# A change to a kernel

A Trainium2 kernel in Tile. Each change is traced through the code before it is run; then its result is given, and at the end why.

## The kernel

This version passes the check below. Parts that the changes do not touch are left out, as marked.

~~~python
import math
from contextlib import ExitStack
import concourse.bass as bass
import concourse.tile as tile
from concourse import mybir
from concourse._compat import with_exitstack
from concourse.bass import ds, ts
from concourse.masks import make_identity
F32 = mybir.dt.float32
I32 = mybir.dt.int32
AF = mybir.ActivationFunctionType
ALU = mybir.AluOpType
AX = mybir.AxisListType
PSUM = bass.MemoryType.PSUM
P = 128
NH = 16
DH = 8
EPS = 1e-5
PATH = [(3, 0), (3, 1), (0, 1), (0, 2), (1, 2), (3, 2)]
PAIR_AT = [1, 2, 6, 7, 11, 12]
BORDERS = {(0, 0): (1, 1), (0, 1): (0, 0), (1, 0): (3, 3), (1, 1): (2, 0), (2, 1): (4, 2)}
@with_exitstack
# ... lines 23 to 42 left out
):
    nc = tc.nc
    B, L, D = x.shape
    M, C = ctx_768.shape[1:]
    R, _, E = Wg.shape
    F = W1.shape[2]
    NF = F // P
    BB = 4
    NB = B // BB
    TB = BB * L
# ... lines 53 to 61 left out
        def __getattr__(self, name):
            f = getattr(nc.gpsimd, name)
            return lambda *a, **kw: tc.keep_in_program_order(f(*a, **kw))
    gp = Pinned()
    const = ctx.enter_context(tc.tile_pool(name="const", bufs=1))
    keep = ctx.enter_context(tc.tile_pool(name="keep", bufs=1))
    work = ctx.enter_context(tc.tile_pool(name="work", bufs=2))
    small = ctx.enter_context(tc.tile_pool(name="small", bufs=3))
    p_m = ctx.enter_context(tc.tile_pool(name="p_m", bufs=2, space=PSUM))
    scope = ExitStack()
    p_tr = scope.enter_context(tc.tile_pool(name="p_tr", bufs=2, space=PSUM))
    p_sc = scope.enter_context(tc.tile_pool(name="p_sc", bufs=2, space=PSUM))
    def banks2(name):
        return p_sc.tile([P, 2, 512], F32, tag="sc", name=name)
    def bank_tr(name):
        return p_tr.tile([P, 512], F32, tag="tr", name=name)
    def bank(name):
        return p_m.tile([P, 512], F32, tag="m", name=name)
    x_sb = keep.tile([P, B, D], F32, name="x_sb")
    ctx_sb = keep.tile([M, B, C], F32, name="ctx_sb")
    wkv_n = const.tile([P, 2, C], F32, name="wkv_n")
    wq_n = const.tile([D, D], F32, name="wq_n")
    cols_n = const.tile([E * NF, P], F32, name="cols_n")
    bqc = const.tile([P, 1], F32, name="bqc")
    wkT = const.tile([C + 1, D], F32, name="wkT")
    wvT = const.tile([C + 1, D], F32, name="wvT")
    nc.scalar.dma_start(wkv_n, Wkv.rearrange("(t p) c -> p t c", p=P))
    wg_sb = const.tile([D, R, E], F32, name="wg_sb")
# ... lines 90 to 94 left out
    ident = const.tile([P, P], F32, name="ident")
# ... lines 96 to 108 left out
    NROW = R * E + 2
    row_n = const.tile([1, NROW], F32, name="row_n")
# ... lines 111 to 115 left out
    bo_row = const.tile([1, D], F32, name="bo_row")
    nc.sync.dma_start(bo_row, bo.rearrange("(o d) -> o d", o=1))
    wo_n = const.tile([D, D], F32, name="wo_n")
    nc.sync.dma_start(wo_n, Wo)
    blk = const.tile([P, 2 * D], F32, name="blk")
    zero = const.tile([P, P], F32, name="zero")
    nc.vector.memset(zero, 0.0)
    ones = const.tile([1, P], F32, name="ones")
    nc.vector.memset(ones, 1.0)
    half = const.tile([P, BB], F32, name="half")
    nc.vector.memset(half, -0.5)
    HG = 4
    NG = NH // HG
    GW = HG * DH
    hmask = const.tile([P, HG], F32, name="hmask")
    NHALF = 2
    NT = B // NHALF
    NP = len(PATH)
    CW, ID, RW = 2 * D, 2 * D + E, 2 * D + 8
    rows = [keep.tile([P, NT, RW], F32, name=f"rows{i}") for i in range(NHALF)]
    hot = [keep.tile([P, P], F32, name=f"hot{i}") for i in range(NHALF)]
    GR = 32
    NR = P // GR
    cws = [keep.tile([P, P], F32, name=f"cws{i}") for i in range(NHALF)]
    def row(b, lo, n):
        return rows[b // NT][:, b % NT, lo : lo + n]
    akeep = ctx.enter_context(tc.tile_pool(name="akeep", bufs=1))
    MP = P // 2
    MR = M - MP
    HR = NH // 2
    HP = HG // 2
    vm = [akeep.tile([P, BB, HP * (D + 2 * DH)], F32, name=f"vm{i}") for i in range(2)]
    vr = [akeep.tile([HR * MR, BB, D], F32, name=f"vr{i}") for i in range(2)]
    nc.vector.memset(vm[0], 0.0)
    CT = 2 * MP + HR * MR
    ctxT = [akeep.tile([C + 1, BB, CT], F32, name=f"ctxT{i}") for i in range(2)]
    ctx0 = akeep.tile([C + 1, BB, M], F32, name="ctx0")
    gp.memset(ctx0[C : C + 1, :, :], 1.0)
    one = akeep.tile([P, HP, GW], F32, name="one")
# ... lines 155 to 158 left out
    one_r = akeep.tile([HR * MR, D], F32, name="one_r")
    def fill_left():
        gp.memset(one_r, 1.0)
        for base, sign in ((0, 1), (MR - 1, -1)):
            gp.affine_select(
                out=one_r, in_=one_r, compare_op=ALU.is_ge, fill=0.0, base=base,
                pattern=[[0, 2], [-sign * MR, HR], [0, DH]], channel_multiplier=sign,
            )
    wg_rows = const.tile([P, R, E, D], F32, name="wg_rows")
    W_2, W_B, WW = F, F + NF * D, F + NF * D + NF
    wall = const.tile([P, E, WW], F32, name="wall")
    dram = ctx.enter_context(tc.tile_pool(name="dram", bufs=1, space=bass.MemoryType.DRAM))
    wg_turned = dram.tile([R * E, D], F32, name="wg_turned")
    def load_experts():
        nc.sync.dma_start(wall[:, :, 0:W_2], W1.rearrange("e d f -> d e f"))
        for e in range(E):
            nc.sync.dma_start(
                wall[:, e, W_2:W_B].rearrange("p (c d) -> p c d", d=D),
                W2[e].rearrange("(c p) d -> p c d", p=P),
            )
        for g in range(NR):
            for t in range(2):
                at = g * GR + t * E
                nc.sync.dma_start(blk[at : at + E, ts(t, D)], b2)
    class Norm:
        def __init__(self, n, tag):
            self.mv = small.tile([P, n, 2], F32, tag=f"mv{tag}", name=f"mv{tag}")
            self.rstd = small.tile([P, n], F32, tag=f"rstd{tag}", name=f"rstd{tag}")
            self.n = n
        def stats(self, i, row):
            st = small.tile([P, 6], F32, tag="st", name="st")
            nc.vector.bn_stats(st, row)
            nc.vector.bn_aggr(self.mv[:, i, :], st)
        def scale(self):
            nc.vector.tensor_scalar(self.rstd, self.mv[:, :, 1], EPS, None, ALU.add)
            gp.tensor_tensor(self.rstd, self.rstd, half[:, 0 : self.n], ALU.pow)
        def apply(self, i, dst, row, eng):
            eng.tensor_scalar(
                dst, row, self.mv[:, i, 0:1], self.rstd[:, i : i + 1], ALU.subtract, ALU.mult
            )
    awork = ctx.enter_context(tc.tile_pool(name="awork", bufs=2))
    class SumNorm(Norm):
        def stats(self, i, row):
            mean, sq = self.mv[:, i, 0:1], self.mv[:, i, 1:2]
            junk = awork.tile([P, D], F32, tag="summed", name="summed")
            nc.scalar.activation(junk, row, AF.Identity, scale=1.0 / D, accum_out=mean)
            junk = awork.tile([P, D], F32, tag="summed", name="summed")
            nc.scalar.activation(junk, row, AF.Square, bias=mean, scale=-1.0, accum_out=sq)
        def scale(self):
            gp.tensor_scalar(self.rstd, self.mv[:, :, 1], 1.0 / D, EPS, ALU.mult, ALU.add)
            gp.tensor_tensor(self.rstd, self.rstd, half[:, 0 : self.n], ALU.pow)
    def mm(*args, **kw):
        nc.tensor.matmul(*args, **kw)
    def tp(*args):
        nc.tensor.transpose(*args)
    rows_b = const.tile([P, NROW], F32, name="rows_b")
    bo_b = const.tile([P, D], F32, name="bo_b")
    woT = const.tile([D, D], F32, name="woT")
    tg = const.tile([P, 2], F32, name="tg")
    NX = 6
    NPT = NP * NT
    NK = NPT + NP + 2 * NX
    num_p = const.tile([P, NT], I32, name="num_p")
    num = const.tile([P, NT], F32, name="num")
    edge = const.tile([P, 2, NT], F32, name="edge")
    tie = const.tile([P, E, E], F32, name="tie")
    steps_e = const.tile([P, 2, NP], F32, name="steps_e")
    below = const.tile([P, P], F32, name="below")
    ones_pp = const.tile([P, P], F32, name="ones_pp")
    before = const.tile([P, NK], F32, name="before")
    def routing_constants():
# ... lines 230 to 236 left out
        num_i = const.tile([P, NT], I32, name="num_i")
        g.iota(num_i, pattern=[[1, NT]], base=0, channel_multiplier=0)
        g.tensor_copy(num, num_i)
        edge_i = const.tile([P, 2, NT], I32, name="edge_i")
# ... lines 241 to 260 left out
        keys = const.tile([P, P], F32, name="keys")
        k3 = keys.rearrange("p (c t) -> p c t", t=NT)
        for at in range(E * E):
# ... lines 264 to 270 left out
        cols_k = const.tile([P, NK], F32, name="cols_k")
# ... lines 272 to 285 left out
        key_p = const.tile([P, 1], F32, name="key_p")
        nc.vector.tensor_reduce(key_p, keys, AX.X, ALU.add)
        nc.vector.tensor_scalar(before, cols_k, key_p, None, ALU.is_gt)
    curp = ctx.enter_context(tc.tile_pool(name="curp", bufs=2))
    sorted_rows = [dram.tile([NT * P, RW], F32, name=f"sorted{i}") for i in range(NHALF)]
    GATE_1, GATE_2 = 5, 10
    lgs, plans, loads = {}, {}, {}
    def after(ins, other, why):
        tc.add_manual_dep(
            ins.ins, other.ins.name,
            mybir.DependencyInfo(mybir.DependencyClass.Sync, mybir.DependencyReason.DATA),
            reason=why,
        )
    def advance(steps, n=None):
        while n is None or n > 0:
            try:
                next(steps)
            except StopIteration:
                return
            if n is not None:
                n -= 1
    def turn_rows(h, g, dst):
        ps = bank("ps_c")
        for j in range(BB):
            tp(ps[:, ts(j, P)], rows[h][:, g * BB + j, 0:D], ident)
        nc.scalar.copy(dst, ps)
    def turn_logits(h, g):
        gT = curp.tile([D, TB], F32, tag="gT", name="gT")
        turn_rows(h, g, gT)
        return gT
    def logits(r, gT):
        ps = bank("ps_lg")
        for j in range(BB):
            mm(ps[:, ts(j, E)], gT[:, ts(j, P)], wg_sb[:, r, :], start=True, stop=True)
        return ps
    def add_bg(h, r, g, ps):
        if g == 0:
            lgs[h] = small.tile([P, NT, E], F32, tag="lg", name="lg")
        nc.vector.tensor_tensor(
            lgs[h][:, ts(g, BB), :],
            ps[:, : BB * E].rearrange("p (t e) -> p t e", e=E),
            rows_b[:, ts(r, E)].unsqueeze(1).to_broadcast([P, BB, E]),
            ALU.add,
        )
    prods = {}
    def multiply(h, r, t, behind=None):
        prods[h, t] = work.tile([P, E, D], F32, tag="lp", name="lp", bufs=4)
        ins = gp.tensor_tensor(
            prods[h, t], rows[h][:, t, 0:D].unsqueeze(1).to_broadcast([P, E, D]), wg_rows[:, r],
            ALU.mult,
        )
        if behind is not None:
            after(ins, behind, "one tile for each piece of work")
    def sum_up(h, t):
        if h not in lgs:
            lgs[h] = small.tile([P, NT, E], F32, tag="lg", name="lg")
        nc.vector.tensor_reduce(lgs[h][:, t, :], prods.pop((h, t)), AX.X, ALU.add)
    def add_bg_all(h, r):
        nc.vector.tensor_tensor(
            lgs[h], lgs[h], rows_b[:, ts(r, E)].unsqueeze(1).to_broadcast([P, NT, E]), ALU.add
        )
    def gate(h, eng=nc.vector):
        lg = lgs.pop(h)
        n = NT
        d = small.tile([P, n, E, E], F32, tag="d", name="d")
# ... lines 351 to 360 left out
        top = small.tile([P, n, E], F32, tag="rank", name="rank")
# ... lines 362 to 373 left out
        mx = small.tile([P, n, 1], F32, tag="gmx", name="gmx")
# ... lines 375 to 378 left out
        dm = small.tile([P, n, E], F32, tag="dm", name="dm")
        nc.vector.tensor_tensor(dm, top, lg, ALU.mult)
        yield
        d2 = small.tile([P, n, 1], F32, tag="d2", name="d2")
# ... lines 383 to 392 left out
    def count(h):
        ps = bank("ps_n")
        mm(ps[:, :P], hot[h], ones_pp, start=True, stop=True)
        cnt = small.tile([P, P], F32, tag="cnt", name="cnt")
        nc.scalar.copy(cnt, ps[:, :P])
        return cnt
    def pairs_of(tile):
        return tile[:, NT:].rearrange("p (i n) -> p i n", i=3)[:, :, 0 : 2 * NT]
    def route(h, cnt):
        ps = bank("ps_pos")
        mm(ps[:, :NK], cnt, before, start=True, stop=False)
        mm(
            ps[:, :NPT].rearrange("p (i n) -> p i n", i=3), below, pairs_of(hot[h]),
            start=False, stop=True,
        )
        return ps
    def places(h, ps):
        pm = small.tile([P, NP, NT], F32, tag="pm", name="pm")
# ... lines 411 to 416 left out
        pos = small.tile([P, NT], F32, tag="pos", name="pos")
        nc.vector.tensor_reduce(pos, pm.rearrange("p c t -> p t c"), AX.X, ALU.add)
        pos_i = small.tile([P, NT], I32, tag="pos_i", name="pos_i")
        nc.vector.tensor_scalar(pos_i, pos, 4.0, None, ALU.mult)
        start = small.tile([P, NP + 2 * NX], F32, tag="start", name="start")
        nc.vector.tensor_copy(start, ps[:, NPT:NK])
        return pos_i, start
    def scatter(h, pos_i, t, done, behind):
        ins = nc.gpsimd.indirect_dma_start(
            out=sorted_rows[h],
            out_offset=bass.IndirectOffsetOnAxis(ap=pos_i[:, t : t + 1], axis=0),
            in_=rows[h][:, t, :],
            in_offset=None,
        )
        for other in done:
            tc.declare_no_dep(ins.ins, other.ins.name, reason="rows of their own")
        for ld in loads.get(h, []):
            after(ins, ld, "the rows before were loaded")
        if behind is not None:
            after(ins, behind, "one store for each piece of work")
        done.append(ins)
    def load(h, done):
        loads[h] = []
        for g in range(NT // BB):
            ins = nc.sync.dma_start(
                rows[h][:, ts(g, BB), :],
                sorted_rows[h].rearrange("(t p) w -> p t w", p=P)[:, ts(g, BB), :],
            )
            for st in done:
                after(ins, st, "all rows were stored")
            loads[h].append(ins)
    def plan(h, start):
        v = nc.vector
        n_e = 2 * NT
        nums = small.tile([P, n_e + NX], F32, tag="nums", name="nums")
        z = small.tile([P, NT, NP], F32, tag="z", name="z")
# ... lines 453 to 457 left out
        z2 = small.tile([P, NT, 2, NP], F32, tag="z2", name="z2")
# ... lines 459 to 467 left out
        y = small.tile([P, NX, NT - 1], F32, tag="y", name="y")
# ... lines 469 to 475 left out
        nums_i = small.tile([1, n_e + NX], I32, tag="nums_i", name="nums_i")
        v.tensor_copy(nums_i, nums[0:1, :])
        yield
        act = small.tile([P, 2, NX], F32, tag="act", name="act")
# ... lines 480 to 485 left out
        sel = small.tile([P, n_e, E], F32, tag="sel", name="sel")
# ... lines 487 to 491 left out
        selx = small.tile([P, NX, NT], F32, tag="selx", name="selx")
# ... lines 493 to 502 left out
    def take(h):
        return curp.tile([D, NT * P], F32, tag="curT", name="curT")
    def turn_half(h, g, c):
        turn_rows(h, g, c[:, ts(g, TB)])
    def turn_weights2(h):
        ps = bank("ps_cw")
        tp(ps[:, :P], cws[h], ident)
        cwT = curp.tile([P, P], F32, tag="cwT", name="cwT")
        nc.scalar.copy(cwT, ps[:, :P])
        return cwT
    def biases(cwT):
        pss = []
        for g, ps in enumerate((
            p_h.tile([P, 512], F32, tag="h", name="ps_bh"),
            p_y.tile([P, 512], F32, tag="y", name="ps_by"),
            bank("ps_b2"),
            bank("ps_b2"),
        )):
            at = slice(g * GR, (g + 1) * GR)
            mm(ps[:, : 2 * D], cwT[at, :], blk[at, :], start=True, stop=True)
            pss.append(ps)
        return pss
    def add_biases(h, g, pss):
        at = rows[h][:, ts(g, 2), 0:D]
        nc.vector.tensor_tensor(
            at, at, pss[g][:, : 2 * D].rearrange("p (t d) -> p t d", d=D), ALU.add
        )
    def keep_weights(h):
        nc.vector.tensor_copy(
            cws[h].rearrange("p (g c) -> p g c", c=GR)[:, :, 0 : 2 * E]
            .rearrange("p g (t e) -> p g t e", e=E),
            rows[h][:, :, CW:ID].rearrange("p (g t) e -> p g t e", t=2),
        )
    def piece_weights(h, sel, selx):
        cw = rows[h][:, :, CW:ID]
        w = small.tile([P, NT, 2, E], F32, tag="pw", name="pw")
# ... lines 539 to 542 left out
        pw = small.tile([P, 2 * NT], F32, tag="pws", name="pws")
        nc.vector.tensor_reduce(pw, w.rearrange("p t k e -> p (t k) e"), AX.X, ALU.add)
        wx = small.tile([P, 3, 2, NT], F32, tag="pwx", name="pwx")
# ... lines 546 to 550 left out
        pwx = small.tile([P, NX], F32, tag="pwxs", name="pwxs")
        nc.vector.tensor_reduce(pwx, wx.rearrange("p i j t -> p (i j) t"), AX.X, ALU.add)
        return pw, pwx
    def warm(n):
        ps = banks2("ps_warm")
        for _ in range(n):
            mm(ps[:, 0, :P], zero, zero, start=True, stop=True)
    junk = const.tile([1, 1], F32, name="junk")
    nc.scalar.copy(junk, zero[0:1, 0:1])
    wqT = const.tile([D, D], F32, name="wqT")
    def warm_tr(n):
        ps = bank_tr("ps_warm")
        for _ in range(n):
            mm(ps[:, :P], zero, zero, start=True, stop=True)
    def turn_wkv():
        ps = bank("ps_wkv")
        for t in range(2):
            tp(ps[:C, ts(t, P)], wkv_n[:, t, :], ident)
        for t, w in ((0, wkT), (1, wvT)):
            nc.vector.tensor_copy(
                w[0:C, :].rearrange("c (h d) -> c h d", d=DH),
                ps[:C, : 2 * D].rearrange("c (h t d) -> c t h d", t=2, d=DH)[:, t],
            )
    def turn_wq():
        ps = bank_tr("ps_wq")
        tp(ps[:, :P], wq_n, ident)
        nc.scalar.copy(wqT, ps[:, :P])
    kT = akeep.tile([D, B, M], F32, name="kT")
    qT = [akeep.tile([D, TB], F32, name=f"qT{i}") for i in range(NB)]
    norms = {}
    def norm_of(table, kind, b, n):
        norm = kind(n, f"{n}{kind.__name__[0]}")
        for j in range(n):
            table[b + j] = norm, j
    def stats_x(b):
        norm, j = norms[b]
        norm.stats(j, x_sb[:, b, :])
    def norm_x(b, eng):
        norm, j = norms[b]
        norm.apply(j, row(b, 0, D), x_sb[:, b, :], eng)
    def turn_ctx(i):
        ps = bank("ps_ct")
        for j in range(BB):
            tp(ps[:C, ts(j, M)], ctx_sb[:, i * BB + j, :], ident[:M, :M])
        if i == 0:
            nc.scalar.copy(ctx0[0:C, :, :].rearrange("c b m -> c (b m)"), ps[:C, : BB * M])
        else:
            spread_ctx(
                ctxT[i % 2][0:C, :, :], ps[:C, : BB * M].rearrange("c (b m) -> c b m", m=M)
            )
    def spread_ctx(dst, src):
        for lo, n, m0, m1 in ((0, 2, 0, MP), (2 * MP, HR, MP, M)):
            nc.scalar.copy(
                dst[:, :, lo : lo + n * (m1 - m0)].rearrange("c b (n m) -> c b n m", n=n),
                src[:, :, m0:m1].unsqueeze(2).to_broadcast([src.shape[0], BB, n, m1 - m0]),
            )
    def keys(i):
        ps = bank("ps_k")
        mm(
            ps[:, : BB * M].rearrange("d (b m) -> d b m", m=M), wkT,
            ctxT[i % 2][:, :, MP : MP + M] if i else ctx0, start=True, stop=True,
        )
        nc.scalar.copy(kT[:, ts(i, BB), :].rearrange("d b m -> d (b m)"), ps[:, : BB * M])
    xnTs = {}
    def turn_x(i, lo=0, hi=BB):
        ps = bank("ps_xt")
        for j in range(lo, hi):
            tp(ps[:, ts(j, P)], row(i * BB + j, 0, D), ident)
        at = slice(lo * P, hi * P)
        xnTs[i] = awork.tile([P, TB], F32, tag="xnT", name="xnT")
        nc.scalar.copy(xnTs[i][:, at], ps[:, at])
    def queries(i, lo=0, hi=BB):
        ps = bank("ps_q")
        at = slice(lo * P, hi * P)
        mm(ps[:, at], wqT, xnTs.pop(i)[:, at], start=True, stop=True)
        nc.scalar.activation(qT[i][:, at], ps[:, at], AF.Identity, bias=bqc)
    pss_v = {}
    def values(i, done=True):
        ps = pss_v[i] = bank("ps_v")
        for j in range(BB):
            mm(ps[:, ts(j, D)], ctxT[i % 2][:, j, 0 : 2 * MP], wvT, start=True, stop=True)
        if done:
            for j in range(BB):
                values_done(i, j, nc.scalar.copy)
    def values_done(i, j, copy):
        for k in range(2):
            copy(
                vm[i % 2][ts(k, MP), j, :]
                .rearrange("m (j n) -> m j n", j=HP)[:, :, k * DH : k * DH + D]
                .rearrange("m j (g n) -> m j g n", g=NG)[:, :, :, 0:DH],
                pss_v[i][ts(k, MP), ts(j, D)]
                .rearrange("m (g j k d) -> m k j g d", g=NG, j=HP, k=2)[:, k],
            )
    def values_left(i):
        ps = bank("ps_vr")
        for j in range(BB):
            mm(
                ps[: HR * MR, ts(j, D)], ctxT[i % 2][:, j, 2 * MP : CT], wvT,
                start=True, stop=True,
            )
        v = ps[: HR * MR, :].rearrange("m (b d) -> m b d", d=D)
        if i == 0:
            return v
        left = awork.tile([HR * MR, BB, D], F32, tag="left", name="left", bufs=1)
        nc.scalar.copy(left, v)
        values_left_done(i, left, gp)
    def values_left_done(i, v, eng):
        eng.tensor_tensor(
            vr[i % 2], v, one_r.unsqueeze(1).to_broadcast([HR * MR, BB, D]), ALU.mult
        )
    def spread_keys(b, eng=gp):
        km = awork.tile([D, HG, M], F32, tag="km", name="km")
        eng.tensor_tensor(
            km,
            kT[:, b, :].unsqueeze(1).to_broadcast([D, HG, M]),
            hmask.unsqueeze(2).to_broadcast([D, HG, M]),
            ALU.mult,
        )
        return km
    beats = []
    def scores(b, km):
        q = qT[b // BB][:, ts(b % BB, L)]
        scs = []
        for u in range(2):
            sc = banks2("sc")
            for g in range(2):
                at = slice((2 * u + g) * GW, (2 * u + g + 1) * GW)
                mm(
                    sc[:, g, : HG * M],
                    q[at, :],
                    km[at, :, :].rearrange("d h m -> d (h m)"),
                    start=True,
                    stop=True,
                )
            scs.append(sc)
        return scs
    def weights(scs, then=None):
        ex = awork.tile([P, NH * M], F32, tag="ex", name="ex")
        left = ex[:, NH * MP :].rearrange("l (h m) -> l h m", m=MR)
        d = awork.tile([P, NH, M], F32, tag="d", name="d", bufs=1)
        for u, sc in enumerate(scs):
            sv = sc[:, :, : HG * M].rearrange("l g (h m) -> l g h m", m=M)
            mx = small.tile([P, 2, HG], F32, tag="mx", name="mx")
            beats.append(nc.vector.tensor_reduce(mx, sv, AX.X, ALU.max))
            if u and then:
                then()
            nc.vector.tensor_tensor(
                d[:, ts(u, HR), :].rearrange("l (g h) m -> l g h m", h=HG),
                sv,
                mx.unsqueeze(3).to_broadcast([P, 2, HG, M]),
                ALU.subtract,
            )
            nc.scalar.activation(
                ex[:, ts(u, HR * MP)].rearrange("l (h m) -> l h m", m=MP),
                d[:, ts(u, HR), 0:MP], AF.Exp, scale=1.0 / math.sqrt(DH),
            )
        nc.scalar.activation(left, d[:, :, MP:M], AF.Exp, scale=1.0 / math.sqrt(DH))
        return ex
    def turn_weights(ex, exT, u):
        ps = bank_tr("ps_tr")
        if u < 2:
            for j in range(HR // 2):
                tp(ps[:, ts(j, L)], ex[:, ts(u * HR // 2 + j, 2 * MP)], ident)
            nc.scalar.copy(exT[:, ts(u, TB)], ps)
        else:
            for j in range(2):
                at = NH * MP + j * HR * MR
                tp(ps[: HR * MR, ts(j, L)], ex[:, at : at + HR * MR], ident)
            nc.scalar.copy(exT[: HR * MR, 2 * TB :], ps[: HR * MR, : 2 * L])
    def attend(b, exT):
        ps = bank("ps_av")
        i, j = b // BB % 2, b % BB
        for w in range(2):
            for k in range(HP + 1):
                for g in range(NG):
                    at = slice(g * GW, (g + 1) * GW)
                    if k < HP:
                        v = vm[i][:, j, k * D + g * GW : k * D + (g + 1) * GW]
                        weights, lo = one[:, k, :] if w == 0 else v, (g * HP + k) * L
                        moving = exT[:, lo : lo + L]
                    else:
                        weights = one_r[:, at] if w == 0 else vr[i][:, j, at]
                        lo = 2 * TB + g // 2 * L
                        moving = exT[: HR * MR, lo : lo + L]
                    mm(ps[at, ts(w, L)], weights, moving, start=(k == 0), stop=(k == HP))
        return ps
    def over_sums(ps):
        rs = awork.tile([D, L], F32, tag="rs", name="rs")
        nc.vector.reciprocal(rs, ps[:, 0:L])
        oT = awork.tile([D, L], F32, tag="oT", name="oT")
        beats.append(nc.vector.tensor_tensor(oT, ps[:, ts(1, L)], rs, ALU.mult))
        return oT
    def put_out(b, oT, bank):
        ps = bank("ps_o")
        mm(ps[:, :D], oT, woT, start=True, stop=True)
        nc.vector.scalar_tensor_tensor(
            row(b, D, D), ps[:, :D], tg[:, 0:1], x_sb[:, b, :],
            ALU.mult, ALU.add,
        )
    norms0 = Norm(1, "b"), Norm(1, "c"), Norm(BB - 2, "d")
    norms0[0].stats(0, x_sb[:, 0, :])
    norms0[0].scale()
    nc.vector.tensor_reduce(
        hmask, ident.rearrange("p (g k d) -> p k g d", k=HG, d=DH), AX.XY, ALU.add
    )
    fill_left()
    warm(6)
    norms0[0].apply(0, row(0, 0, D), x_sb[:, 0, :], nc.vector)
    turn_wkv()
    turn_ctx(0)
    warm_tr(1)
    turn_wq()
    turn_x(0, 0, 1)
    warm_tr(2)
    norms0[1].stats(0, x_sb[:, 1, :])
    norms0[1].scale()
    keys(0)
    warm_tr(1)
    queries(0, 0, 1)
    warm_tr(3)
    for j in range(2, BB):
        norms0[2].stats(j - 2, x_sb[:, j, :])
    norms0[2].scale()
    kms = {0: spread_keys(0, nc.vector), 1: spread_keys(1)}
    norms0[1].apply(0, row(1, 0, D), x_sb[:, 1, :], nc.vector)
    scs = scores(0, kms.pop(0))
    spread_ctx(ctxT[0], ctx0)
    turn_x(0, 1, 2)
    warm_tr(2)
    queries(0, 1, 2)
    values(0, False)
    left0 = values_left(0)
    warm_tr(3)
    ex = {0: weights(scs, lambda: values_done(0, 0, nc.scalar.copy))}
    values_left_done(0, left0, nc.vector)
    for j in range(1, BB):
        values_done(0, j, nc.vector.tensor_copy)
    for j in range(2, BB):
        norms0[2].apply(j - 2, row(j, 0, D), x_sb[:, j, :], gp)
    gp.memset(ctxT[1][C : C + 1, :, :], 1.0)
    gp.memset(blk, 0.0)
    load_experts()
    wgT = const.tile([R * E, D], F32, name="wgT")
    spread = {}
    def spread_rows():
        ps = spread[0] = bank_tr("ps_rows")
        mm(ps[:, :NROW], ones, row_n, start=True, stop=True)
        mm(ps[:, ts(1, D)], ones, bo_row, start=True, stop=True)
        tp(ps[:, 32 : 32 + E * NF], cols_n, ident[: E * NF, : E * NF])
        tp(ps[:, ts(2, D)], wo_n, ident)
        tp(ps[: R * E, ts(3, D)], wg_sb.rearrange("d r e -> d (r e)"), ident)
    def rows_done():
        ps = spread.pop(0)
        nc.vector.tensor_copy(rows_b, ps[:, :NROW])
        nc.scalar.activation(tg, rows_b[:, R * E : NROW], AF.Tanh)
# ... lines 806 to 811 left out
        )
        gp.tensor_scalar(bo_b, bo_b, tg[:, 0:1], None, ALU.mult)
        nc.sync.dma_start(wg_turned, wgT)
        nc.sync.dma_start(
            wg_rows.rearrange("p r e d -> p (r e) d"), wg_turned.unsqueeze(0).to_broadcast([P, R * E, D])
        )
    def residual(i):
        gp.tensor_tensor(
            x_sb[:, ts(i, BB), :], x_sb[:, ts(i, BB), :],
            bo_b.unsqueeze(1).to_broadcast([P, BB, D]), ALU.add,
        )
    norms1 = {}
    def stats_x1(b):
        norm, j = norms1[b]
        norm.stats(j, row(b, D, D))
        if j == norm.n - 1:
            norm.scale()
    def norm_x1(b, eng):
        norm, j = norms1[b]
        norm.apply(j, row(b, 0, D), row(b, D, D), eng)
    for b, kind, n in (
        (0, SumNorm, 4), (4, Norm, 3), (7, Norm, 1), (8, SumNorm, 4), (12, SumNorm, 2), (14, Norm, 2)
    ):
        norm_of(norms1, kind, b, n)
    for b, kind, n in ((4, Norm, 2), (6, SumNorm, 2), (8, Norm, 4), (12, SumNorm, 4)):
        norm_of(norms, kind, b, n)
    by_sums = [b for b in range(B) if type(norms1[b][0]) is SumNorm]
    extra = {b: [] for b in range(B)}
    early = {b: [] for b in range(B)}
    amid = {b: [] for b in range(B)}
    behind = {b: [] for b in range(B)}
    amid_exp = {b: [] for b in range(B)}
    constants = routing_constants()
    def spread_more():
        kms[3] = spread_keys(3)
    extra[0] += [
        lambda: turn_x(0, 2, BB), lambda: turn_ctx(1), spread_rows, lambda: queries(0, 2, BB)
    ]
    extra[1] += [lambda: keys(1)]
    amid[0] += [rows_done]
    behind[0] += [spread_more, lambda: residual(0)]
    amid[0] += [
        lambda: stats_x(6), lambda: stats_x(4), lambda: stats_x(5), lambda: norms[4][0].scale()
    ]
    behind[0] += [lambda: norm_x(4, gp), lambda: norm_x(5, gp)]
    extra[1] += [lambda: stats_x(7)]
    behind[1] += [lambda: norms[6][0].scale(), lambda: norm_x(6, gp), lambda: norm_x(7, gp), lambda: gp.memset(vm[1], 0.0)]
    extra[2] += [lambda: values_left(1), lambda: turn_x(1)]
    amid[2] += [lambda: queries(1)]
    extra[3] += [lambda: values(1)]
    behind[1] += [lambda: advance(constants, 1)]
    early[2] += [lambda: advance(constants, 2)]
    for b in (2, 5, 6):
        behind[b] += [lambda: advance(constants, 1)]
    for b, j in ((1, 8), (2, 9), (2, 10), (3, 11)):
        behind[b] += [lambda j=j: stats_x(j)]
    for b, j in ((6, 12), (7, 13), (8, 14), (8, 15)):
        amid_exp[b] += [lambda j=j: stats_x(j)]
    for i in range(2, NB):
        b = (i - 1) * BB
        at = b + i - 2
        behind[at - 1] += [
            lambda b=b: norms[b + BB][0].scale(), lambda b=b: norm_x(b + BB, gp),
            lambda b=b: norm_x(b + BB + 1, gp),
        ]
        early[at] += [lambda b=b: norm_x(b + BB + 2, gp), lambda b=b: norm_x(b + BB + 3, gp)]
        extra[b] += [lambda i=i: turn_ctx(i)]
        extra[b + 1] += [lambda i=i: keys(i), lambda i=i: values_left(i)]
        early[b + 2] += [lambda i=i: turn_x(i)]
        extra[b + 2] += [lambda i=i: queries(i)]
        extra[b + 3] += [lambda i=i: values(i)]
    for i in range(1, NB):
        extra[i * BB - 1] += [lambda i=i: residual(i)]
    for b in by_sums:
        if b < 13:
            amid_exp[b + 2] += [lambda b=b: stats_x1(b)]
    for b, js in ((5, (0, 1)), (6, (2, 3)), (7, (4, 5, 6))):
        behind[b] += [lambda j=j: norm_x1(j, gp) for j in js]
    behind[8] += [lambda: norm_x1(7, nc.vector)]
    early[B - 1] += [lambda j=j: norm_x1(j, gp) for j in range(8, 12)]
    first, stores = {}, []
    def turned0(g):
        first["gT"] = turn_logits(0, g)
    def logits0(g):
        first["lg"] = logits(0, first["gT"])
    def logits0_done(g):
        add_bg(0, 0, g, first["lg"])
    def gate0():
        first["gate"] = gate(0, gp)
        advance(first["gate"], GATE_1)
    def counted0():
        first["cnt"] = count(0)
    def routed0():
        first["ps"] = route(0, first["cnt"])
    def placed0():
        first["pos"], start = places(0, first["ps"])
        first["plan"] = plan(0, start)
    def stored0(t):
        scatter(0, first["pos"], t, stores, beats[-1])
    early[7] += [lambda: turned0(0)]
    behind[7] += [lambda: logits0(0), lambda: logits0_done(0)]
    extra[9] += [lambda: turned0(1)]
    amid[9] += [lambda: logits0(1), lambda: logits0_done(1)]
    behind[9] += [gate0]
    behind[10] += [counted0, lambda: advance(first["gate"], GATE_2 - GATE_1)]
    extra[11] += [lambda: advance(first["gate"], 1)]
    behind[11] += [lambda: advance(first["gate"]), routed0, placed0, lambda: stored0(0)]
    stores_at = {(12, 0): 1, (12, 1): 2, (12, 2): 3, (13, 0): 4, (13, 1): 5, (13, 2): 6, (14, 0): 7}
    for b in range(12, 15):
        behind[b] += [lambda: advance(first["plan"], 5)]
    def number(nums_i, i, n, top):
        return nc.values_load_multi_w_load_instructions(
            nums_i[0:1, i : i + n], engines=[mybir.EngineType.DVE], min_val=0, max_val=top,
            skip_runtime_bounds_check_because="a sum of at most one number in that range",
        )[1]
# ... lines 927 to 930 left out
    NU = len(units)
    AHEAD = 4
    state = {}
    pieces = {}
    def bring(p, i):
        h = p % NHALF
        kind, k = units[i]
        c, nums_i = state[p]["c"], state[p]["nums"]
        if kind == "tile":
            (e,) = number(nums_i, k, 1, E - 1)
            wb = work.tile([P, WW], F32, tag="wb", name="wb", bufs=AHEAD + 1)
# ... lines 942 to 944 left out
        else:
            (t,) = number(nums_i, 2 * NT + 2 * k[0] + k[1], 1, NT - 1)
            wb = wall[:, k[0] + k[1], :]
            moving = work.tile([D, P], F32, tag="cx", name="cx", bufs=len(BORDERS))
# ... lines 949 to 954 left out
    def begin():
        advance(first["plan"])
        sel, selx, nums_i = plans.pop(0)
        state[0] = {"c": take(0), "nums": nums_i, "sel": (sel, selx)}
        for i in range(AHEAD):
            bring(0, i)
    extra[B - 1] += [begin]
    o = {}
    for b in range(B):
        if b + 2 < B and b + 2 not in kms:
            kms[b + 2] = spread_keys(b + 2)
        exT = awork.tile([P, 2 * TB + 2 * L], F32, tag="exT", name="exT")
        turn_weights(ex[b], exT, 0)
        for f in early[b]:
            f()
        if b + 1 < B:
            scs = scores(b + 1, kms.pop(b + 1))
        turn_weights(ex[b], exT, 1)
        turn_weights(ex.pop(b), exT, 2)
        for f in extra[b]:
            f()
        def put_before(b=b):
            if b:
                put_out(b - 1, o.pop(b - 1), bank_tr)
            for f in amid_exp[b]:
                f()
        if b + 1 < B:
            ex[b + 1] = weights(scs, put_before)
        else:
            put_before()
        if b and b - 1 not in by_sums:
            stats_x1(b - 1)
        ps_av = attend(b, exT)
        if b == B - 1:
            nc.scalar.activation(junk, zero[0:1, 0:1], AF.Gelu_apprx_tanh)
            stats_x1(13)
            turn_half(0, 0, state[0]["c"])
            for j in (12, 13):
                norm_x1(j, gp)
        for f in amid[b]:
            f()
        o[b] = over_sums(ps_av)
        for f in behind[b]:
            f()
        n = len(beats)
        for k in range(3):
            if (b, k) in stores_at:
# ... lines 1002 to 1005 left out
    p_h = ctx.enter_context(tc.tile_pool(name="p_h", bufs=3, space=PSUM))
    p_y = ctx.enter_context(tc.tile_pool(name="p_y", bufs=3, space=PSUM))
    out_rows = out.rearrange("b l d -> (b l) d")
    stored = []
    def first_layer(pc):
        wb, moving, at = pc
        ps = p_h.tile([P, 512], F32, tag="h", name="ps_h")
        hT = work.tile([P, NF, P], F32, tag="hT", name="hT", bufs=4)
        for fc in range(NF):
            mm(ps[:, ts(fc, P)], wb[:, ts(fc, P)], moving, start=True, stop=True)
        for fc in range(NF):
            nc.scalar.activation(
                hT[:, fc, :], ps[:, ts(fc, P)], AF.Gelu_apprx_tanh,
                bias=wb[:, W_B + fc : W_B + fc + 1],
            )
        return hT
    def second_layer(pc, hT, w):
        wb, moving, at = pc
        y = p_y.tile([P, 512], F32, tag="y", name="ps_y")[:, 0:D]
        for fc in range(NF):
            mm(
                y, hT[:, fc, :], wb[:, W_2 + fc * D : W_2 + (fc + 1) * D],
                start=(fc == 0), stop=(fc == NF - 1),
            )
        return nc.vector.scalar_tensor_tensor(at, y, w, at, ALU.mult, ALU.add)
    def gated(h, t):
        res = work.tile([P, D], F32, tag="res", name="res", bufs=4)
        nc.vector.scalar_tensor_tensor(
            res, rows[h][:, t, 0:D], tg[:, 1:2], rows[h][:, t, D : 2 * D], ALU.mult, ALU.add
        )
        return res
    def finish(h, t, id_i, res=None):
        if res is None:
            res = gated(h, t)
        ins = nc.gpsimd.indirect_dma_start(
            out=out_rows,
            out_offset=bass.IndirectOffsetOnAxis(ap=id_i[:, t : t + 1], axis=0),
            in_=res,
            in_offset=None,
        )
        for other in stored:
            tc.declare_no_dep(ins.ins, other.ins.name, reason="rows of their own")
        stored.append(ins)
    late = []
    sums = []
    def phase(p, first_mid=()):
# ... lines 1052 to 1056 left out
        for i, f in enumerate(first_mid):
            mid[i].append(f)
        if r == R - 1:
            id_i = small.tile([P, NT], I32, tag="id_i", name="id_i")
            nc.vector.tensor_copy(id_i, rows[h][:, :, ID])
        def at(where, i):
            def put(f):
                where[i].append(f)
                return f
            return put
        at(mid, 0 if p else 1)(lambda: turn_half(h, 1, state[p]["c"]))
        @at(mid, 6)
        def _():
            v["cwT"] = turn_weights2(h)
        @at(mid, 10)
        def _():
            v["pss"] = biases(v["cwT"])
            add_biases(h, 0, v["pss"])
            add_biases(h, 1, v["pss"])
        at(mid, 11)(lambda: add_biases(h, 2, v["pss"]))
        at(mid, 12)(lambda: add_biases(h, 3, v["pss"]))
        if ro < R:
            s = 1 if p else 2
            if p:
                @at(post, 0)
                def _():
                    multiply(o, ro, NT - 1)
                    if (o, NT - 2) in prods:
                        sum_up(o, NT - 2)
                @at(post, s)
                def _():
                    sum_up(o, NT - 1)
                    add_bg_all(o, ro)
                    v["gate"] = gate(o)
                    advance(v["gate"], GATE_1)
            else:
                @at(mid, 0)
                def _():
                    v["gT"] = turn_logits(o, 0)
                @at(mid, 1)
                def _():
                    add_bg(o, ro, 0, logits(ro, v["gT"]))
                @at(mid, s)
                def _():
                    v["gT"] = turn_logits(o, 1)
                @at(mid, s + 1)
                def _():
                    v["lg"] = logits(ro, v["gT"])
                @at(post, s + 1)
                def _():
                    add_bg(o, ro, 1, v["lg"])
                    v["gate"] = gate(o)
                    advance(v["gate"], GATE_1)
            at(post, s + 2)(lambda: advance(v["gate"], GATE_2 - GATE_1))
            at(post, s + 3)(lambda: advance(v["gate"]))
            @at(mid, s + 3)
            def _():
                v["cnt"] = count(o)
            @at(mid, s + 4)
            def _():
                v["pos"] = route(o, v["cnt"])
            @at(post, s + 4)
            def _():
                v["pos_i"], start = places(o, v["pos"])
                v["done"] = []
                scatter(o, v["pos_i"], 0, v["done"], None)
                v["plan"] = plan(o, start)
            for t in range(1, NT):
                @at(post, s + 4 + t)
                def _(t=t):
                    scatter(o, v["pos_i"], t, v["done"], sums[-1])
                    if t == NT - 1:
                        load(o, v["done"])
            for i in range(s + 6, s + 12):
                at(post, i)(lambda: advance(v["plan"], 2))
            @at(post, s + 12)
            def _():
                advance(v["plan"])
                state[p + 1] = {"c": take(o), "nums": plans[o][2]}
            at(mid, NU - 2)(lambda: turn_half(o, 0, state[p + 1]["c"]))
            @at(post, NU - 1)
            def _():
                sel, selx, _ = plans.pop(o)
                state[p + 1]["w"] = piece_weights(o, sel, selx)
                keep_weights(o)
        if r < R - 1:
            if p:
# ... lines 1144 to 1146 left out
                ):
                    at(post, i)(lambda t=t: multiply(h, r + 1, t))
                    at(post, k)(lambda t=t: sum_up(h, t))
            else:
                for t in range(NT - 1):
                    at(post, 13 + t)(lambda t=t: multiply(h, r + 1, t, sums[-1]))
                    if t < NT - 2:
                        at(post, 15 + t)(lambda t=t: sum_up(h, t))
        for i, u in enumerate(units):
            pc = pieces.pop((p, i))
            hT = first_layer(pc)
            for f in mid[i]:
                f()
            while late:
                late.pop()()
            for f in post[i]:
                f()
# ... lines 1164 to 1166 left out
            def second(pc=pc, hT=hT, i=i, kind=u[0], k=u[1]):
                if kind == "border":
                    k = 2 * k[0] + k[1]
                w = state[p]["w"][kind == "border"][:, k : k + 1]
                if i == NU - 1 and r == R - 1:
                    second_layer((pc[0], pc[1], v["res"]), hT, v["w"])
                    finish(h, NT - 1, id_i, v["res"])
                    return
                sums.append(second_layer(pc, hT, w))
                if r == R - 1:
                    n = i - NT - len(BORDERS)
                    done = {-1: 0, 0: 1, 1: 4, 2: 2, 3: 5, 4: 3, 5: 6}
                    if n in done:
                        finish(h, done[n], id_i)
                    elif i == NU - 2:
                        v["res"] = gated(h, NT - 1)
                        v["w"] = small.tile([P, 1], F32, tag="wl", name="wl")
# ... lines 1184 to 1186 left out
                        )
            late.append(second)
    def put_last():
        put_out(B - 1, o.pop(B - 1), bank)
        stats_x1(B - 1)
        state[0]["w"] = piece_weights(0, *state[0].pop("sel"))
        keep_weights(0)
    def norm_last():
        for b in (14, 15):
            norm_x1(b, nc.vector)
# ... lines 1197 to 1200 left out
_INS = [
# ... lines 1202 to 1205 left out
_OUTS = [((16, 128, 128), "float32")]
def kernel(**inputs):
# ... lines 1208 to 1214 left out
    for name in _INS:
        a = _np.ascontiguousarray(inputs[name])
        arrays[f"in_{name}_dram"] = a
        args.append(nc.dram_tensor(f"in_{name}_dram", a.shape, _mybir.dt.from_np(a.dtype), kind="ExternalInput").ap())
    for i, (shape, dtype) in enumerate(_OUTS):
        dt = _mybir.dt.from_np(_np.dtype(dtype))
        args.append(nc.dram_tensor(f"out_{i}_dram", shape, dt, kind="ExternalOutput").ap())
# ... lines 1222 to 1227 left out
~~~

## The check

Each version is built for the chip and then run in the instruction-level simulator with its race detector on. The run must end, and the outputs must be finite and agree with the reference within bounds. A version can fail by a data race, a semaphore race, a deadlock, NaN or inf, wrong values, a read of memory that it has not written, or a refusal by the build. The simulator fills memory that was never written with NaN and refuses most reads of bytes that still belong to an earlier tile. Tile gives a tile its slot at its first write; tiles of one tag take their slots in the order in which the code first writes them, while other ready work may be reordered; a deadlock over slots is found when the kernel is built.

## Change 1, to the kernel above

~~~diff
--- before.py
+++ after.py
@@ -579,7 +579,7 @@
     qT = [akeep.tile([D, TB], F32, name=f"qT{i}") for i in range(NB)]
     norms = {}
     def norm_of(table, kind, b, n):
-        norm = kind(n, f"{n}{kind.__name__[0]}")
+        norm = kind(n, f"{len(table)}_{b}")
         for j in range(n):
             table[b + j] = norm, j
     def stats_x(b):
@@ -588,29 +588,32 @@
     def norm_x(b, eng):
         norm, j = norms[b]
         norm.apply(j, row(b, 0, D), x_sb[:, b, :], eng)
-    def turn_ctx(i):
+    def turn_ctx(i, put=None):
         ps = bank("ps_ct")
         for j in range(BB):
             tp(ps[:C, ts(j, M)], ctx_sb[:, i * BB + j, :], ident[:M, :M])
+        src = ps[:C, : BB * M].rearrange("c (b m) -> c b m", m=M)
         if i == 0:
-            nc.scalar.copy(ctx0[0:C, :, :].rearrange("c b m -> c (b m)"), ps[:C, : BB * M])
+            nc.scalar.copy(ctx0[0:C, :, :], src)
+        elif put:
+            put(lambda: spread_ctx(ctxT[i % 2][0:C, :, :], src))
         else:
-            spread_ctx(
-                ctxT[i % 2][0:C, :, :], ps[:C, : BB * M].rearrange("c (b m) -> c b m", m=M)
-            )
+            spread_ctx(ctxT[i % 2][0:C, :, :], src)
     def spread_ctx(dst, src):
         for lo, n, m0, m1 in ((0, 2, 0, MP), (2 * MP, HR, MP, M)):
             nc.scalar.copy(
                 dst[:, :, lo : lo + n * (m1 - m0)].rearrange("c b (n m) -> c b n m", n=n),
                 src[:, :, m0:m1].unsqueeze(2).to_broadcast([src.shape[0], BB, n, m1 - m0]),
             )
-    def keys(i):
+    def keys(i, put=None):
         ps = bank("ps_k")
         mm(
             ps[:, : BB * M].rearrange("d (b m) -> d b m", m=M), wkT,
             ctxT[i % 2][:, :, MP : MP + M] if i else ctx0, start=True, stop=True,
         )
-        nc.scalar.copy(kT[:, ts(i, BB), :].rearrange("d b m -> d (b m)"), ps[:, : BB * M])
+        def done():
+            nc.scalar.copy(kT[:, ts(i, BB), :].rearrange("d b m -> d (b m)"), ps[:, : BB * M])
+        put(done) if put else done()
     xnTs = {}
     def turn_x(i, lo=0, hi=BB):
         ps = bank("ps_xt")
@@ -619,29 +622,32 @@
         at = slice(lo * P, hi * P)
         xnTs[i] = awork.tile([P, TB], F32, tag="xnT", name="xnT")
         nc.scalar.copy(xnTs[i][:, at], ps[:, at])
-    def queries(i, lo=0, hi=BB):
+    def queries(i, lo=0, hi=BB, put=None):
         ps = bank("ps_q")
         at = slice(lo * P, hi * P)
         mm(ps[:, at], wqT, xnTs.pop(i)[:, at], start=True, stop=True)
-        nc.scalar.activation(qT[i][:, at], ps[:, at], AF.Identity, bias=bqc)
+        def done():
+            nc.scalar.activation(qT[i][:, at], ps[:, at], AF.Identity, bias=bqc)
+        put(done) if put else done()
     pss_v = {}
-    def values(i, done=True):
+    def values(i, put=None):
         ps = pss_v[i] = bank("ps_v")
         for j in range(BB):
             mm(ps[:, ts(j, D)], ctxT[i % 2][:, j, 0 : 2 * MP], wvT, start=True, stop=True)
-        if done:
-            for j in range(BB):
-                values_done(i, j, nc.scalar.copy)
-    def values_done(i, j, copy):
-        for k in range(2):
-            copy(
-                vm[i % 2][ts(k, MP), j, :]
-                .rearrange("m (j n) -> m j n", j=HP)[:, :, k * DH : k * DH + D]
-                .rearrange("m j (g n) -> m j g n", g=NG)[:, :, :, 0:DH],
-                pss_v[i][ts(k, MP), ts(j, D)]
-                .rearrange("m (g j k d) -> m k j g d", g=NG, j=HP, k=2)[:, k],
-            )
-    def values_left(i):
+        if put:
+            put(lambda: values_done(i, nc.scalar.copy))
+    def values_done(i, copy):
+        src = pss_v.pop(i).rearrange("m (b g j k d) -> m j k b g d", b=BB, g=NG, j=HP, k=2)
+        dst = vm[i % 2].rearrange("m b (j n) -> m j b n", j=HP)
+        for j in range(HP):
+            for k in range(2):
+                at = ts(k, MP)
+                copy(
+                    dst[at, j, :, k * DH : k * DH + D]
+                    .rearrange("m b (g n) -> m b g n", g=NG)[:, :, :, 0:DH],
+                    src[at, j, k],
+                )
+    def values_left(i, put=None):
         ps = bank("ps_vr")
         for j in range(BB):
             mm(
@@ -651,9 +657,11 @@
         v = ps[: HR * MR, :].rearrange("m (b d) -> m b d", d=D)
         if i == 0:
             return v
-        left = awork.tile([HR * MR, BB, D], F32, tag="left", name="left", bufs=1)
-        nc.scalar.copy(left, v)
-        values_left_done(i, left, gp)
+        def done():
+            left = awork.tile([HR * MR, BB, D], F32, tag="left", name="left", bufs=1)
+            nc.scalar.copy(left, v)
+            values_left_done(i, left, gp)
+        put(done) if put else done()
     def values_left_done(i, v, eng):
         eng.tensor_tensor(
             vr[i % 2], v, one_r.unsqueeze(1).to_broadcast([HR * MR, BB, D]), ALU.mult
@@ -778,13 +786,12 @@
     turn_x(0, 1, 2)
     warm_tr(2)
     queries(0, 1, 2)
-    values(0, False)
+    values(0)
     left0 = values_left(0)
     warm_tr(3)
-    ex = {0: weights(scs, lambda: values_done(0, 0, nc.scalar.copy))}
+    ex = {0: weights(scs)}
     values_left_done(0, left0, nc.vector)
-    for j in range(1, BB):
-        values_done(0, j, nc.vector.tensor_copy)
+    values_done(0, nc.vector.tensor_copy)
     for j in range(2, BB):
         norms0[2].apply(j - 2, row(j, 0, D), x_sb[:, j, :], gp)
     gp.memset(ctxT[1][C : C + 1, :, :], 1.0)
@@ -830,10 +837,13 @@
         norm, j = norms1[b]
         norm.apply(j, row(b, 0, D), row(b, D, D), eng)
     for b, kind, n in (
-        (0, SumNorm, 4), (4, Norm, 3), (7, Norm, 1), (8, SumNorm, 4), (12, SumNorm, 2), (14, Norm, 2)
+        (0, SumNorm, 1), (1, Norm, 1), (2, SumNorm, 1), (3, Norm, 1), (4, Norm, 3), (7, Norm, 1),
+        (8, SumNorm, 4), (12, SumNorm, 2), (14, Norm, 2),
     ):
         norm_of(norms1, kind, b, n)
-    for b, kind, n in ((4, Norm, 2), (6, SumNorm, 2), (8, Norm, 4), (12, SumNorm, 4)):
+    for b, kind, n in (
+        (4, Norm, 2), (6, SumNorm, 2), (8, Norm, 4), (12, SumNorm, 2), (14, Norm, 2)
+    ):
         norm_of(norms, kind, b, n)
     by_sums = [b for b in range(B) if type(norms1[b][0]) is SumNorm]
     extra = {b: [] for b in range(B)}
@@ -858,33 +868,37 @@
     behind[1] += [lambda: norms[6][0].scale(), lambda: norm_x(6, gp), lambda: norm_x(7, gp), lambda: gp.memset(vm[1], 0.0)]
     extra[2] += [lambda: values_left(1), lambda: turn_x(1)]
     amid[2] += [lambda: queries(1)]
-    extra[3] += [lambda: values(1)]
+    copies = []
+    put = copies.append
+    extra[3] += [lambda: values(1, put)]
     behind[1] += [lambda: advance(constants, 1)]
     early[2] += [lambda: advance(constants, 2)]
-    for b in (2, 5, 6):
+    early[3] += [lambda: advance(constants, 1)]
+    for b in (5, 6):
         behind[b] += [lambda: advance(constants, 1)]
-    for b, j in ((1, 8), (2, 9), (2, 10), (3, 11)):
+    for b, j in ((1, 8), (2, 9), (2, 10), (3, 11), (6, 14), (7, 15)):
         behind[b] += [lambda j=j: stats_x(j)]
-    for b, j in ((6, 12), (7, 13), (8, 14), (8, 15)):
+    for b, j in ((6, 12), (8, 13)):
         amid_exp[b] += [lambda j=j: stats_x(j)]
     for i in range(2, NB):
         b = (i - 1) * BB
         at = b + i - 2
+        if i == NB - 1:
+            behind[at - 1] += [lambda b=b: norms[b + BB + 2][0].scale()]
         behind[at - 1] += [
             lambda b=b: norms[b + BB][0].scale(), lambda b=b: norm_x(b + BB, gp),
             lambda b=b: norm_x(b + BB + 1, gp),
         ]
         early[at] += [lambda b=b: norm_x(b + BB + 2, gp), lambda b=b: norm_x(b + BB + 3, gp)]
-        extra[b] += [lambda i=i: turn_ctx(i)]
-        extra[b + 1] += [lambda i=i: keys(i), lambda i=i: values_left(i)]
+        extra[b] += [lambda i=i: turn_ctx(i, put)]
+        extra[b + 1] += [lambda i=i: keys(i, put), lambda i=i: values_left(i, put)]
         early[b + 2] += [lambda i=i: turn_x(i)]
-        extra[b + 2] += [lambda i=i: queries(i)]
-        extra[b + 3] += [lambda i=i: values(i)]
+        extra[b + 2] += [lambda i=i: queries(i, put=put)]
+        extra[b + 3] += [lambda i=i: values(i, put)]
     for i in range(1, NB):
         extra[i * BB - 1] += [lambda i=i: residual(i)]
-    for b in by_sums:
-        if b < 13:
-            amid_exp[b + 2] += [lambda b=b: stats_x1(b)]
+    for b, at in ((0, 2), (2, 4), (8, 10), (9, 12), (10, 13), (11, 13), (12, 14)):
+        amid_exp[at] += [lambda b=b: stats_x1(b)]
     for b, js in ((5, (0, 1)), (6, (2, 3)), (7, (4, 5, 6))):
         behind[b] += [lambda j=j: norm_x1(j, gp) for j in js]
     behind[8] += [lambda: norm_x1(7, nc.vector)]
@@ -976,8 +990,9 @@
         def put_before(b=b):
             if b:
                 put_out(b - 1, o.pop(b - 1), bank_tr)
-            for f in amid_exp[b]:
+            for f in copies + amid_exp[b]:
                 f()
+            copies.clear()
         if b + 1 < B:
             ex[b + 1] = weights(scs, put_before)
         else:
~~~

### Trace

1. The diff in order.
- `norm_of`: tags in pool `small` become `mv{len(table)}_{b}` and `rstd...`.
- `turn_ctx`, `keys`, `queries`, `values`, `values_left`: the PSUM evacuations of tag `m` (2 banks) can be passed to `put`. Writes go to ctxT, kT, qT, vm, vr.
- `values_done`: four copies looping over head pair j and parity k, all batches at once.
- Startup: `weights(scs)` without `then`; `values_done(0, nc.vector.tensor_copy)` afterwards.
- The norms1 and norms tables are split differently.
- Schedules: `copies` list, constants step moved, stats moved, extra scale for norm 14.
- `put_before`: runs `copies + amid_exp[b]`, then clears.

2. Norm tags. norms1 starts at 0, so its tags are 0_0, 1_1, 2_2, 3_3, 4_4, 7_7, 8_8, 12_12, 14_14. norms starts empty with b=4: 0_4, 2_6, 4_8, 8_12, 10_14. No tag repeats, and norms0 keeps b, c, d. Fourteen tags replace six (4S, 3N, 1N, 2S, 2N, 4N). Growth is 8 × 2 tiles × 3 buffers × 32 B = 1536 B per partition. The full total cannot be formed, because shapes are left out. Each tag now serves one object, so no slot wait remains on them.

3. `values_done` shapes. vm is [128, 4, 288]; the view `m b (j n) -> m j b n` has n=144. `dst[at, j, :, k*8 : k*8+128]` is [64, 4, 128], then [64, 4, 4, 8] after the g split and `0:DH`. The source 512 = 4·4·2·2·8, and `src[at, j, k]` is [64, 4, 4, 8] with columns b·128 + g·32 + j·16 + k·8 + d. The old form at batch b read the same column and wrote vm offset b·288 + j·144 + k·8 + g·32 + d. The sets are equal over all b, j, k. The pattern has three free dims, as the old one had. ACT and DVE may both read PSUM and write SBUF.

4. Does anything miss group 0? `values(0)` has `put=None` and copies nothing, but `values_done(0, nc.vector.tensor_copy)` follows before attend(0). Banks ps_v and ps_vr are the only two `m` tiles between; the warm calls use `tr`. `pss_v.pop` happens once per i: 0 directly, 1 to 3 through `put`. Covered.

5. Do deferred writes precede their readers in program order, which is what Tile tracks? Flush at b comes inside `weights`, after extra[b] and before attend(b).
- values(1): put at extra[3], flushed at 3, vm[1]; reader attend(4). The memset of vm[1] is in behind[1], earlier.
- turn_ctx(2): flushed at 4 into ctxT[0]; keys(2) in extra[5].
- keys(2) and values_left(2): flushed at 5; spread_keys(8) is called at b=6; vr[0] is read by attend(8).
- queries(2): flushed at 6; scores(8) runs at b=7.
- values(2): flushed at 7 into vm[0], while attend(7) follows. Does that clobber it? 7//4%2 = 1, so attend(7) reads vm[1].
- Group 3: ctxT[1] at 8, kT and vr[1] at 9 (spread_keys(12) at b=10, attend(12)), qT[3] at 10 (scores(12) at 11), vm[1] at 11 with last old reader attend(7).
The last flush holding a copy is b=11, and `weights` is called there since b+1 < 16. Every reader is later.

6. Closures. `i`, `src`, `ps` and `v` are locals of each call. `put = copies.append` stays bound to the same list because `copies.clear()` keeps the object. The `put` inside phase's `at` is local to that function. No callback appends while the list is run, and `copies + amid_exp[b]` is a fresh list.

7. Slots of tag `m` with deferral. b=5: keys and values_left hold both banks, and no other `m` tile comes before the flush, because put_out uses `bank_tr`. b=9: extra[9] gets keys(3), values_left(3), and then `turned0(0..)` in its second form, `turned0(1)`, whose `bank("ps_c")` is a third tile. Its transposes come in the code before the copy that frees the keys bank. Does this deadlock?

8. The transpose into ps_c waits for the release of ps_k. That release needs only the keys matmul and `nc.scalar.copy(kT[...])`. The copy needs no gT, no ps_c and no Pool result that depends on them. The ACT copy of ps_c stands earlier in code but is not ready, and other ready work may be reordered, so the kT copy can go first. In the printed lines only `gp` calls are pinned. The `ps_av` tile then needs a bank released, as that of ps_vr is by the copy into `left` (bufs=1), which needs the Pool read of left from i=2, long before.

9. Pinned Pool order at b=9: spread_keys(11), norm_x(14), norm_x(15), then `values_left_done`, then gate0 in behind[9]. Only gate0 depends on gT through the logits, and it stands last. The wait graph has no cycle. amid[9] holds ps_av and ps_lg, two banks, and frees each with a DVE read that nothing later blocks.

10. Input norms. Group 8: stats at behind[1], [2], [2], [3]; scale in behind[3] is appended after stats_x(11). Group 12, a SumNorm of two: stats_x(12) at amid_exp[6], stats_x(13) at amid_exp[8], scale at behind[8]. Group 14: stats at behind[6] and [7], scale `norms[14]` at behind[8], applied at early[9]. x_sb of 12 to 15 is changed by residual(3) only in extra[11]. All mv columns are written before the scales read them.

11. Output norms. `by_sums` is 0, 2, 8 to 13. Their stats: 0 at 2, 2 at 4, 8 at 10, 9 at 12, 10 and 11 at 13, 12 at 14, and 13 at b=15 by the explicit call. The others go through `b - 1 not in by_sums`: 1 at 2, 3 at 4, 4 to 7 at 5 to 8, 14 at 15, with 15 in put_last. Each follows its put_out, which is at b+1. norm_x1(0,1) is at behind[5], (2,3) at behind[6]. Group 8 scales on j=3 at b=13, and its use is early[15]. Group 12 scales after 13 and is applied in the same b=15 block. No group is scaled early or never.

12. Changing between bn statistics and ACT sums changes only rounding. SumNorm with n=1 scales at j=0 with mv[:, :, 1] written. The constants generator is advanced six times before and after; one step moves from behind[2] to early[3], keeping order. Its body is partly left out.

13. ctx0's copy now takes 3-D views of both sides, each [C, 4, M] in the same order, and `ps` is contiguous. Same bytes.

14. Weighing: no fault was met. The riskiest new access is the ps_c write at b=9 with both `m` banks still held. It is closed by `nc.scalar.copy(kT[:, ts(i, BB), :]...)`, which depends only on its own matmul. Smaller doubts are the 1536 B of growth and the unseen lines. The forecast is that the version passes.

Verdict before the run: it passes the check (chance of passing: 85 in 100).

### Result

The version deadlocked.

~~~text
DeadlockException: Deadlock detected!
Tile ps_c_1291 (needed by I-1292, InstMatmult from kernel.py::213) is waiting for a slot of tag 'm' of pool 'p_m' (bufs=2); all of that tag's slots are held by ps_k_1283, ps_vr_1285.
If the tiles on a line above must be live at the same time, raise bufs= for their tag or give some of them another tag.
  line 1237, in kernel: with _tile.TileContext(nc) as tc:
~~~

## Trying a fix

The message names `ps_c_1291`, whose transpose I-1292 waits while `ps_k_1283` and `ps_vr_1285` hold both slots of tag `m`. Recounted, `extra[9]` runs `keys(3, put)`, `values_left(3, put)` and `turned0(1)`: one matmul and four follow those two tiles, then tile `gT`, then `ps_c`. The change moved the copies that free both banks into `copies`, run only in `put_before`, so they stand behind the `ps_c` work. Step 7 asked the question; step 8 relied on a reordering that the build did not find, likely because the ACT copy of `ps_c` stands first. One cure is to let those copies precede the third tile. Running `turned0(1)` from `amid_exp[9]` does that and keeps the deferral. Elsewhere, where copies are deferred, `early[b]` and `extra[b]` open at most two `m` tiles before the flush, as in `extra[5]`.

~~~diff
--- before.py
+++ after.py
@@ -925,5 +925,5 @@
     early[7] += [lambda: turned0(0)]
     behind[7] += [lambda: logits0(0), lambda: logits0_done(0)]
-    extra[9] += [lambda: turned0(1)]
+    amid_exp[9] += [lambda: turned0(1)]
     amid[9] += [lambda: logits0(1), lambda: logits0_done(1)]
     behind[9] += [gate0]
~~~

`put_before` runs `copies` before `amid_exp[9]`, so the `kT` and `left` copies precede `ps_c` in the code and depend on nothing from it. `logits0(1)` in `amid[9]` still follows `gT`, and rows 4 to 7 were normalised by `behind[8]`. No tile or byte is added. The order of tag `m` becomes `ps_k`, `ps_vr`, `ps_c`, `ps_av`, `ps_lg`. What remains is a later fault that the build had not reached, or the 1536 B growth. Chance of passing: 86 in 100.

The patched version passed the check.

The run confirms that running `turned0(1)` after `copies` clears the deadlock, and that neither a later fault nor the 1536 B of growth fails the check; it was not run on a chip. It does not test why the scheduler stopped. The patch cures the fault for the check and keeps every deferral. It gives up the earlier place of the `ps_c` transposes and the `gT` copy. The printed lines show no other place where a tile of tag `m` is opened while the list holds the last uses of both banks.

## Why change 1 failed

A slot of tag `m` is free again only once the last use of its tile has been scheduled, and the build refuses a program when a first write waits for a slot and the scheduler reaches no release that would free one. The build shows that this held here even though the kT copy's only visible producer is its own matmul. Why the scheduler did not take that copy first is not printed; a likely reading is that ACT issues in written order here, with the copy of `ps_c` first.

In the kernel before the change, `keys` and `values_left` each copied out immediately, so the last use of each bank stood in the code before `turned0(1)`.

On a chip. The build stops while the instructions are being ordered, so no program exists and nothing reaches a chip.

The trace in hindsight. Step 7 found the exact place: "`bank("ps_c")` is a third tile", with both banks held. Step 8 then closed it wrongly with "so the kT copy can go first". It took the rule that other ready work may be reordered as a promise that in this kernel ACT would take the kT copy ahead of the copy of `ps_c`, which stands first. Nothing printed promises that.

The absence of a data cycle, repeated in step 9 as "The wait graph has no cycle", was treated as enough. Step 7 had in effect made the count in code order that matters, three tiles against `bufs=2`, and it should have been left standing as the main risk. Step 14 named the right access as the riskiest but leaned on the same assumption, and 85 was too confident.

To carry over. When a change defers PSUM evacuations into a list, take each first write of that tag before the list runs, including those of entries appended later to the same schedule, and count its tile together with the earlier tiles of the tag whose last use stands later in the code. A tile whose last use stands before that write does not count. Where the engines issue in written order, as under `tc.manual_schedule`, a count above `bufs` should be treated as a likely deadlock even if the release copy has no data dependence on the blocked tile.
